# A change to a kernel

A Trainium2 kernel in raw Bass for eight cores. Each change is traced through the code before it is run; then its result is given, and at the end why.

## The inputs

From the reference program:

~~~python
kernel_name = 'mk_prb_d1_jaxref_4096_4121f2'
def setup_inputs(seed: int = 0):
    np.random.seed(seed)
    _w = jnp.asarray
    def _L0_attn_setup():
        import jax, jax.numpy as jnp
        import numpy as np
        EMB = 4096
        HEADS = 32
        SCALE = 4
        D = EMB // HEADS
        HKV = HEADS // SCALE
        B, S = (2, 2048)
        key = jax.random.key(seed)
        ks = jax.random.split(key, 7)
        std = 0.02
        return {'x': jax.random.normal(ks[0], (B, S, EMB), jnp.float32), 'Wq': jax.random.normal(ks[1], (EMB, D, HEADS), jnp.float32) * std, 'bq': jnp.zeros((D, HEADS), jnp.float32), 'Wk': jax.random.normal(ks[2], (EMB, D, HKV), jnp.float32) * std, 'bk': jnp.zeros((D, HKV), jnp.float32), 'Wv': jax.random.normal(ks[3], (EMB, D, HKV), jnp.float32) * std, 'bv': jnp.zeros((D, HKV), jnp.float32)}
    _L0_attn_in = _L0_attn_setup()
    def _L0_ffn_setup():
        import jax, jax.numpy as jnp
        import numpy as np
        LORA_RANK = 16
        LORA_ALPHA = 16
        LORA_SCALE = LORA_ALPHA / LORA_RANK
        key = jax.random.key(seed)
        k1, k2, k3, k4, k5 = jax.random.split(key, 5)
        B, S, D_IN, D_OUT, N_LORA, R = (8, 2048, 4096, 4096, 3, LORA_RANK)
        std = 1.0 / np.sqrt(D_IN)
        x = jax.random.normal(k1, (B, S, D_IN), dtype=jnp.float32)
        weight = jax.random.truncated_normal(k2, -3.0, 3.0, (D_OUT, D_IN), dtype=jnp.float32) * std
        bias = jax.random.normal(k3, (D_OUT,), dtype=jnp.float32) * 0.01
        lora_A = jax.random.normal(k4, (N_LORA, R, D_IN), dtype=jnp.float32) * std
        lora_B = jax.random.normal(k5, (N_LORA, D_OUT, R), dtype=jnp.float32) * 0.02
        lora_start_indices = jnp.arange(4, dtype=jnp.int64) * 2
        return {'x': x, 'weight': weight, 'bias': bias, 'lora_A': lora_A, 'lora_B': lora_B, 'lora_start_indices': lora_start_indices}
    _L0_ffn_in = _L0_ffn_setup()
    _d = {
        "L0_attn_x": _L0_attn_in["x"],
        "L0_attn_Wq": _L0_attn_in["Wq"],
        "L0_attn_bq": _L0_attn_in["bq"],
        "L0_attn_Wk": _L0_attn_in["Wk"],
        "L0_attn_bk": _L0_attn_in["bk"],
        "L0_attn_Wv": _L0_attn_in["Wv"],
        "L0_attn_bv": _L0_attn_in["bv"],
        "L0_ffn_weight": _L0_ffn_in["weight"],
        "L0_ffn_bias": _L0_ffn_in["bias"],
        "L0_ffn_lora_A": _L0_ffn_in["lora_A"],
        "L0_ffn_lora_B": _L0_ffn_in["lora_B"],
        "L0_ffn_lora_start_indices": _L0_ffn_in["lora_start_indices"],
    }
    _x0 = _d["L0_attn_x"]
    _d["L0_attn_x"] = jax.random.normal(jax.random.fold_in(jax.random.key(seed), 1), (2, 4096, 4096), dtype=_x0.dtype)
    del _x0
    return _d
~~~

## The kernel

This version passes the check below. Parts that the changes do not touch are left out, as marked.

~~~python
from contextlib import ExitStack
import numpy as np
import concourse.bass as bass
import concourse.mybir as mybir
from concourse.bass_utils import run_bass_kernel_spmd
F32 = mybir.dt.float32
BF16 = mybir.dt.bfloat16
I32 = mybir.dt.int32
AF = mybir.ActivationFunctionType
ALU = mybir.AluOpType
AX = mybir.AxisListType.X
P = 128
TPC = 1024
NT = 8
CH = 32
NH = 32
NB = 64
# ... lines 18 to 27 stand in the diff
    at_step = []
    ready_from = [31 + LAG + 2, 63 + LAG + 2]
    late_from = [64, 65]
    step_of = [-1] * (2 * NPRE)
    done = 2 * NPRE
    for n in range(STEPS + 1):
        upto = min(64, 2 * NPRE + (G0 + n * (G1 + G2) + G1) // 33) if n < STEPS else 64
        at_step.append(list(range(done, upto)))
        step_of += [n] * (upto - done)
        for u in range(done, upto):
            if n >= ready_from[u % 2]:
# ... lines 39 to 44 stand in the diff
    xr_d = nc.dram_tensor("xr", [64, P, 512], F32, kind="ExternalInput").ap()
    wall = nc.dram_tensor("wall", [48, P, 4096], F32, kind="ExternalInput").ap()
    wq_d = nc.dram_tensor("wq", [64, P, 2048], F32, kind="ExternalInput").ap()
    bk_d = nc.dram_tensor("bk", [P, 1024], F32, kind="ExternalInput").ap()
    bq_d = nc.dram_tensor("bq", [P, 32], F32, kind="ExternalInput").ap()
    bv_d = nc.dram_tensor("bv", [P, 8], F32, kind="ExternalInput").ap()
    fb_d = nc.dram_tensor("fb", [P, 32], F32, kind="ExternalInput").ap()
    ah_d = nc.dram_tensor("ah", [P, CH * 64], F32, kind="ExternalInput").ap()
# ... lines 53 to 55 left out
    cst_d = nc.dram_tensor("cst", [P, 40], F32, kind="ExternalInput").ap()
    id_d = nc.dram_tensor("ident", [P, P], F32, kind="ExternalInput").ap()
    out_d = nc.dram_tensor("out", [64, P, 512], F32, kind="ExternalOutput").ap()
    scr_q = nc.dram_tensor("scr_q", [TPC, 8, P], BF16, kind="Internal").ap()
    scr_k = nc.dram_tensor("scr_k", [TPC, 8, P], BF16, kind="Internal").ap()
    scr_b = nc.dram_tensor("scr_b", [8, P], F32, kind="Internal").ap()
    top = {"at": (nc.sbuf_base + 31) // 32 * 32}
    def put(name, cols, dt, at):
        return nc.alloc_sbuf_tensor_at(name, [P, cols], dt, offset=at)
    def region(size):
        at = top["at"]
# ... lines 67 to 69 left out
    xnT = put("xnT", CH * TPC, BF16, region(65536))
    ring_at = region(65536)
    ring = [put(f"w{i}", 4096, BF16, ring_at + 8192 * i) for i in range(8)]
    v_at = region(18432)
    vall = put("vall", TPC * 9, BF16, v_at)
# ... lines 75 to 77 left out
    xaT = put("xaT", TPC, BF16, region(2048))
    cst = put("cst_sb", 40, F32, region(160))
    maskM = put("maskM", 32, BF16, region(64))
    ident = put("ident_sb", P, BF16, region(256))
    ones = put("ones", P, BF16, region(256))
    bv = put("bv_sb", 8, F32, region(32))
    bq = put("bq_sb", 32, F32, region(128))
    bqs = put("bqs", 8, F32, region(32))
    fb = put("fb_sb", 32, F32, region(128))
    hm = put("hm", 1, F32, region(32))
# ... lines 88 to 98 left out
    mTs = put("mTs", P, BF16, region(256))
    rden = [put(f"rden{i}", 16, F32, region(64)) for i in range(2)]
    lo_at = region(16384)
# ... lines 102 to 107 stand in the diff
    xt = [put("xt0", 4096, F32, stage_at), put("xt1", 4096, F32, stage_at + 16384),
          put("xt2", 4096, F32, v_at)]
    xn = [put("xn0", 4096, BF16, ring_at + 8192 * 6), put("xn1", 4096, BF16, ring_at + 8192 * 7)]
    qpl = [put(f"qpl{i}", 512, BF16, stage_at + 1024 * i) for i in range(2)]
    kpl = [put(f"kpl{i}", 512, BF16, stage_at + 2048 + 1024 * i) for i in range(2)]
    qp2 = [put(f"qp2{i}", 512, BF16, stage_at + 4096 + 1024 * i) for i in range(2)]
# ... lines 114 to 119 stand in the diff
    with ctx:
        def sem(name):
            return ctx.enter_context(nc.semaphore(name))
        sc = ctx.enter_context(nc.psum_tensor("sc", [P, 2048], F32))
        hi = [ctx.enter_context(nc.psum_tensor(f"pb{i}", [P, 512], F32)) for i in range(4, 8)]
        def bank(i):
            return sc[:, 512 * i:512 * (i + 1)] if i < 4 else hi[i - 4][:]
        s_xl = [sem(f"xl{i}") for i in range(3)]
        s_xr = [sem(f"xr{i}") for i in range(3)]
        s_w = [sem(f"wl{i}") for i in range(8)]
# ... lines 130 to 139 stand in the diff
        s_nmr = sem("nmr")
        s_nD = sem("nD")
        s_sel = sem("sel")
# ... lines 143 to 151 stand in the diff
        s_rden = sem("rden")
        s_att = sem("att")
        s_fev = sem("fev")
        s_add = sem("add")
        s_ln, s_rstd = sem("ln"), sem("rstd")
# ... lines 157 to 162 stand in the diff
        s_kq = sem("kq")
        s_xa = sem("xa")
        s_v = sem("v")
        s_fu = sem("fu")
        s_S, s_ST, s_AV, s_mt = sem("S"), sem("ST"), sem("AV"), sem("mt")
# ... lines 168 to 173 stand in the diff
            for tt in range(NT):
                if tt >= 3:
                    sy.wait_ge(s_nD, tt - 2)
                sy.dma_start(out=xt[tt % 3][:, 0:2048],
                             in_=x_in[tt * P:(tt + 1) * P, 0:2048]).then_inc(s_xl[tt % 3], 16)
            for q in range(64):
                if q == 0:
                    sy.wait_ge(s_nD, 7)
                    sy.wait_ge(s_nA, 7)
                elif q == 2:
                    sy.wait_ge(s_nD, 8)
                    sy.wait_ge(s_nA, 8)
                elif q >= 4:
                    sy.wait_ge(s_qsum, q - 3)
                sy.dma_start(out=stage[q % 4][:], in_=wq_d[q]).then_inc(s_sg[q % 4], 16)
            def unit_turn(u):
# ... lines 190 to 237 stand in the diff
            for s in range(4):
                g.dma_start(out=ring[s][:], in_=wall[s]).then_inc(s_w[s], 16)
            g.wait_ge(s_xl[0], 48)
            g.wait_ge(s_xr[0], 48)
            g.dma_start(out=ring[4][:], in_=wall[4]).then_inc(s_w[4], 16)
            g.wait_ge(s_xl[1], 48)
            g.wait_ge(s_xr[1], 48)
            g.dma_start(out=ring[5][:], in_=wall[5]).then_inc(s_w[5], 16)
            for s in range(2, 4):
                g.wait_ge(s_tr, 32)
                g.dma_start(out=ring[4 + s][:], in_=wall[4 + s]).then_inc(s_w[4 + s], 16)
            for j in range(8):
                if j < 3:
                    g.wait_ge(s_pw, j + 1)
                else:
                    g.wait_ge(s_v, 2 * (j - 2))
                g.dma_start(out=ring[j % 3][:], in_=wall[8 + j]).then_inc(s_w[j % 3], 16)
                if j == 2:
                    g.dma_start(out=aall[:], in_=ah_d).then_inc(s_ab, 16)
                    g.dma_start(out=brow[0:64, :], in_=bh_d).then_inc(s_ab, 16)
                    g.dma_start(out=brow[64:128, :], in_=bh_d).then_inc(s_ab, 16)
            def add_attention(group, lo, hi):
                j, half = group[0] // 8, group[0] % 2
                g.wait_ge(s_att, hi // 16)
                for u in group:
                    g.wait_ge(s_js[u % NBUF], 16 * (u // NBUF + 1))
                dst = out_d.rearrange("(h x) p t -> x p h t", x=2)[half][:, group[0] // 2:group[-1] // 2 + 1,
                                                                        lo - 512 * half:hi - 512 * half]
                src = att[:, j * TPC + lo:j * TPC + hi].unsqueeze(1).broadcast_to([P, len(group), hi - lo])
# ... lines 267 to 285 stand in the diff
        def _(t):
            t.wait_ge(s_id, 16)
            def transposes(tt):
                t.wait_ge(s_nD, tt + 1)
                t.wait_ge(s_nA, tt + 1)
                for k in range(4):
                    if tt >= 1:
                        t.wait_ge(s_tev, 4 * (tt - 1) + k + 1)
                    dst = bank(k).bitcast(BF16)
# ... lines 295 to 298 left out
            def first_keys(tt, s):
                if s == 0 and tt >= 4:
                    t.wait_ge(s_kqev, tt - 3)
# ... lines 302 to 304 left out
                for c in range(8):
                    cc = 8 * s + c
                    mm = t.matmul(bank(4 + tt % 4), xnT[:, cc * TPC + tt * P:cc * TPC + (tt + 1) * P],
# ... lines 308 to 322 left out
            for s in range(4):
                t.wait_ge(s_w[4 + s], 16)
                for tt in range(NT):
                    if s == 0 and tt < 4:
                        t.wait_ge(s_tev, 32)
                    elif s == 0:
                        t.wait_ge(s_kqev, tt + 1)
                    for c in range(8):
                        cc = 8 * s + c
                        mm = t.matmul(bank(tt), xnT[:, cc * TPC + tt * P:cc * TPC + (tt + 1) * P],
                                      ring[4 + s][:, c * 512:(c + 1) * 512], start=(cc == 0), stop=(cc == 31))
                    if s == 3:
# ... lines 335 to 364 stand in the diff
                if i == 0:
                    if half == 0:
# ... lines 367 to 374 stand in the diff
                             start=(i == 0), stop=False)
                else:
                    if u == 0:
# ... lines 378 to 419 stand in the diff
                    nxt = next(ff, None)
                    if nxt is not None:
                        ff_matmul(*nxt)
            feed(G0)
            t.wait_ge(s_const, 3)
            for n in range(STEPS):
                if n < NB:
                    hh, i = n // 4, n % 4
                    if i == 0:
                        t.wait_ge(s_ql[hh % 2], 16 * (hh // 2 + 1))
# ... lines 430 to 436 stand in the diff
                        t.wait_ge(s_max, n)
                    for g in range(4):
                        rows = slice(32 * g, 32 * g + 32)
                        t.matmul(bank(g), qpl[hh % 2][rows, i * P:(i + 1) * P],
                                 kblk[hh % 2][rows, i * 512:(i + 1) * 512], start=True, stop=True).then_inc(s_S, 1)
                feed(G1)
                if n % 8 == 7 and n < NB:
                    t.wait_ge(s_max, n + 1)
                    if n >= LAG + 3:
                        t.wait_ge(s_att, n - LAG - 2)
                    t.transpose(bank(4 + n % 2).bitcast(BF16)[:, 512:512 + P], mbuf[(n // 8) % 2][:],
                                ident[:]).then_inc(s_mt, 1)
                b = n - LAG
                if 0 <= b < NB:
                    hh, i = b // 4, b % 4
                    if i == 0:
                        t.wait_ge(s_k2[hh % 2], 16 * (hh // 2 + 1))
# ... lines 454 to 459 left out
                    for g in range(4):
                        rows = slice(32 * g, 32 * g + 32)
                        t.matmul(bank(g), kp2[hh % 2][rows, i * P:(i + 1) * P],
                                 qblk[hh % 2][rows, i * 512:(i + 1) * 512], start=True, stop=False)
                    for g in range(4):
                        rows = slice(32 * g, 32 * g + 32)
# ... lines 466 to 468 left out
                if 0 <= b < NB:
# ... lines 470 to 474 left out
                    for a in range(16):
                        tok = 16 * b + a
                        av = t.matmul(bank(4 + b % 2)[:, 9 * a:9 * a + 9], ex[b % 2][:, a * P:(a + 1) * P],
                                      vall[:, tok * 9:tok * 9 + 9], start=True, stop=True)
                    av.then_inc(s_AV, 1)
                feed(G2)
            feed(33 * 64)
        @block.scalar
        def _(a):
            for tt in range(3):
# ... lines 485 to 495 stand in the diff
                                .rearrange("(s p) j d -> p s (j d)", s=2),
                                in_=qkv[e % 4][:].rearrange("p (s w) -> p s w", s=2)).then_inc(s_qkst[e % 4], 16)
            for tt in range(NT):
# ... lines 499 to 501 left out
                a.activation(lnv[:], mv[tt % 2][:, 1:2], AF.Ln, bias=epsc[:, 0:1]).then_inc(s_ln, 1)
                a.wait_ge(s_ln, tt + 1)
                if tt >= 2:
                    a.wait_ge(s_nD, tt - 1)
                a.activation(rst[tt % 2][:, 0:1], lnv[:], AF.Exp, scale=-0.5).then_inc(s_rstd, 1)
# ... lines 507 to 510 left out
                a.activation(xn[tt % 2][:, 2048:4096], xt[tt % 3][:, 2048:4096], AF.Identity,
                             bias=rst[tt % 2][:, 1:2], scale=rst[tt % 2][:, 0:1]).then_inc(s_nA, 1)
                if tt + 3 < NT:
# ... lines 514 to 516 left out
                    if tt == 0:
# ... lines 518 to 522 left out
                        a.dma_start(out=lsi[:], in_=lsi_d).then_inc(s_small, 16)
                        a.dma_start(out=bsel[:], in_=bsel_d).then_inc(s_small, 16)
                for k in range(4):
                    a.wait_ge(s_tr, 4 * tt + k + 1)
                    a.activation(xnT[:].rearrange("p (c t) -> p c t", t=TPC)[:, 8 * k:8 * k + 8, tt * P:(tt + 1) * P],
                                 bank(k).bitcast(BF16).rearrange("p (c t) -> p c t", t=P),
                                 AF.Copy).then_inc(s_tev, 1)
# ... lines 530 to 533 left out
                if tt == 3:
                    kq_store(0)
                if tt >= 3:
                    kq_store(tt - 2)
            a.wait_ge(s_bqst, 16)
# ... lines 539 to 610 stand in the diff
                    if c == 4:
                        v.wait_ge(s_xr[tt % 3], 16 * (tt // 3 + 1))
                    st = v.bn_stats(bst[tt % 2][:, 6 * c:6 * c + 6], xt[tt % 3][:, 512 * c:512 * (c + 1)])
# ... lines 614 to 619 left out
                v.scalar_tensor_tensor(rst[tt % 2][:, 1:2], mv[tt % 2][:, 0:1], -1.0, rst[tt % 2][:, 0:1],
                                       ALU.mult, ALU.mult).then_inc(s_nmr, 1)
# ... lines 622 to 624 left out
                v.tensor_scalar(xn[tt % 2][:, 0:2048], xt[tt % 3][:, 0:2048], rst[tt % 2][:, 0:1],
                                rst[tt % 2][:, 1:2], ALU.mult, ALU.add).then_inc(s_nD, 1)
                if tt == 4:
                    v.wait_ge(s_small, 96)
                    v.reduce_sum(bqs[:], bq[:].rearrange("p (j r) -> p j r", r=4), axis=AX).then_inc(s_bqs, 1)
                    v.tensor_copy(maskM[:], cst[:, 4:36]).then_inc(s_const, 1)
                    v.tensor_copy(lsif[:], lsi[:]).then_inc(s_sel, 1)
                    v.wait_ge(s_sel, 1)
                    v.tensor_scalar(cle[:], lsif[:], bsel[:, 0:1], None, ALU.is_le).then_inc(s_sel, 1)
                    v.wait_ge(s_sel, 2)
                    v.reduce_sum(nle[:], cle[:], axis=AX).then_inc(s_sel, 1)
# ... lines 636 to 646 stand in the diff
                v.wait_ge(s_sg[q % 4], 16 * (q // 4 + 1))
                v.tensor_tensor(stage[q % 4][:, 0:1024], stage[q % 4][:, 0:1024], stage[q % 4][:, 1024:2048],
                                ALU.add).then_inc(s_qpair, 1)
            def q_sum(q):
# ... lines 651 to 653 left out
                elif q < 32 and c == 0:
                    v.wait_ge(s_kq, 16)
                elif c == 0:
                    v.wait_ge(s_kq, 20 if s < 2 else 24)
                v.wait_ge(s_qpair, q + 1)
                v.tensor_tensor(ring[4 + s][:, c * 512:(c + 1) * 512], stage[q % 4][:, 0:512],
                                stage[q % 4][:, 512:1024], ALU.add).then_inc(s_qsum, 1)
            def q_weights(lo, hi):
                q_pair(lo)
                for q in range(lo, hi):
# ... lines 664 to 715 stand in the diff
                    v.wait_ge(s_S, 16 * (hh - 1))
                out = kblk[hh % 2][:].rearrange("p (i u e) -> p i u e", i=4, u=4)
                src = kpl[hh % 2][:].rearrange("p (i e) -> p i e", i=4)
                for u in range(4):
                    kb = v.tensor_scalar(out[:, :, u, :], src, cst[:, u:u + 1], None, ALU.mult)
                kb.then_inc(s_kB, 1)
            def q_block(hh):
                v.wait_ge(s_q2[hh % 2], 16 * (hh // 2 + 1))
                if hh >= 2:
                    v.wait_ge(s_ST, 16 * (hh - 1))
                out = qblk[hh % 2][:].rearrange("p (i u d) -> p i u d", i=4, u=4)
                src = qp2[hh % 2][:].rearrange("p (i d) -> p i d", i=4)
                for u in range(4):
                    qb = v.tensor_scalar(out[:, :, u, :], src, cst[:, u:u + 1], None, ALU.mult)
                qb.then_inc(s_qB, 1)
            def m_block(hh):
                if hh >= 2:
# ... lines 733 to 739 stand in the diff
                                mTs[:].unsqueeze(1).broadcast_to([P, 16, P]),
                                maskM[:, off:off + 16].unsqueeze(2).broadcast_to([P, 16, P]),
                                ALU.mult).then_inc(s_M, 1)
            k_block(0)
            for n, mine in enumerate(at_step):
                if n < NB:
                    tile = n // 8
                    if n % 8 == 0 and tile >= 2:
                        v.wait_ge(s_mt, tile - 1)
                    v.wait_ge(s_S, 4 * (n + 1))
                    v.reduce_max(mbuf[tile % 2][:].rearrange("p (g i u) -> p i g u", g=4, i=8)[:, n % 8],
                                 sc[:].rearrange("p (g u e) -> p g u e", g=4, u=4), axis=AX).then_inc(s_max, 1)
                    if n % 8 == 7:
                        v.wait_ge(s_mt, tile + 1)
                        v.tensor_copy(mTs[:], bank(4 + n % 2).bitcast(BF16)[:, 512:512 + P]).then_inc(s_mTs, 1)
# ... lines 755 to 773 left out
def _host_layout(inputs):
# ... lines 775 to 784 left out
    la = f32("L0_ffn_lora_A").reshape(48, CH, P).transpose(2, 1, 0)
    ah = np.zeros((P, CH, 64), np.float32)
# ... lines 787 to 791 left out
    cst = np.zeros((P, 40), np.float32)
    for u in range(4):
# ... lines 794 to 799 stand in the diff
        "wall": wall,
        "wq": np.ascontiguousarray(wqr),
        "bk": np.ascontiguousarray(np.broadcast_to(bk, (P, 1024))),
        "bq": np.ascontiguousarray(f32("L0_attn_bq").reshape(P, 32)),
        "bv": np.ascontiguousarray(f32("L0_attn_bv").reshape(P, 8)),
        "fb": np.ascontiguousarray(f32("L0_ffn_bias").reshape(P, 32)),
        "ah": np.ascontiguousarray(ah.reshape(P, CH * 64)),
        "bh": bh,
        "lsi": np.ascontiguousarray(np.broadcast_to(lsi, (P, 4))),
        "cst": cst,
# ... lines 810 to 829 left out
~~~

## The check

Each version is built for the chip and then run in the instruction-level simulator with its race detector on. The run must end, and the outputs must be finite and agree with the reference within bounds. A version can fail by a data race, a semaphore race, a deadlock, NaN or inf, wrong values, a read of memory that it has not written, or a refusal by the build. The simulator fills memory that was never written with NaN and refuses most reads of bytes that still belong to an earlier tile.

## Change 1, to the kernel above

~~~diff
--- before.py
+++ after.py
@@ -18,10 +18,13 @@
 LAG = 9
 STEPS = NB + LAG + 1
 NPRE = 6
-G0, G1, G2 = 44, 12, 9
+G0, G1, G2 = 88, 13, 8
 NBUF = 4
 VB = (0, 6)
 QB = 2
+XB = 0
+NQ = 64
+NSTREAM = 7 * 64 + 64 + 66 * NPRE
 QSCALE = float(np.float32(1.0) / np.float32(np.sqrt(np.float32(128.0))))
 EPS = 1e-5
 def step_plan():
@@ -39,6 +42,10 @@
                 late_from[u % 2] = min(late_from[u % 2], u)
         done = upto
     return at_step, late_from, step_of
+def fed(q):
+    return (q * NSTREAM) // NQ
+def loads(u):
+    return len([w for w in range(2 * NPRE, u + 1) if w % NBUF == u % NBUF])
 def build():
     nc = bass.Bass("TRN2", target_bir_lowering=False)
     x_in = nc.dram_tensor("x_in", [TPC, 4096], F32, kind="ExternalInput").ap()
@@ -102,6 +109,8 @@
     aall = put("aall", CH * 64, BF16, lo_at)
     bkb = put("bkb", 1024, F32, lo_at + 4096)
     bqb = put("bqb", 1024, F32, lo_at + 8192)
+    bqt = put("bqt", 1024, BF16, lo_at + 4096)
+    bq3 = put("bq3", 1024, BF16, lo_at + 6144)
     qkv = [put(f"qkev{i}", 512, BF16, lo_at + 12288 + 1024 * i) for i in range(4)]
     ex = [put(f"ex{i}", 2048, BF16, lo_at + 4096 * i) for i in range(2)]
     mblk = [put(f"mblk{i}", 2048, BF16, lo_at + 8192 + 4096 * i) for i in range(2)]
@@ -114,6 +123,7 @@
     kp2 = [put(f"kp2{i}", 512, BF16, stage_at + 6144 + 1024 * i) for i in range(2)]
     kblk = [put(f"kblk{i}", 2048, BF16, stage_at + 8192 + 4096 * i) for i in range(2)]
     qblk = [put(f"qblk{i}", 2048, BF16, stage_at + 16384 + 4096 * i) for i in range(2)]
+    qk1 = [put(f"k1ev{i}", 512, BF16, ring_at + 8192 * 3 + 1024 * i) for i in range(8)]
     att = put("att", 8 * TPC, F32, ring_at + 8192 * 4)
     jb = [put(f"jb{i}", 512, F32, ring_at + 8192 * 3 + 2048 * i) for i in range(NBUF)]
     ctx = ExitStack()
@@ -130,10 +140,12 @@
         s_sg = [sem(f"sg{i}") for i in range(4)]
         s_id, s_small, s_bk, s_bqst, s_bqb, s_ab = [sem(x) for x in ("id", "small", "bkl", "bqst", "bql", "ab")]
         s_qkst = [sem(f"qkst{i}") for i in range(4)]
+        s_k1st = sem("k1st")
         s_ql, s_kl, s_q2, s_k2 = [[sem(f"{x}{i}") for i in range(2)] for x in ("ql", "kl", "q2l", "k2l")]
         s_jl = [sem(f"jl{i}") for i in range(NBUF)]
         s_js = [sem(f"js{i}") for i in range(NBUF)]
         s_acc = sem("acc")
+        s_xacc = sem("xacc")
         s_bst = sem("bst")
         s_mv = sem("mv")
         s_eps = sem("eps")
@@ -143,9 +155,9 @@
         s_bqs = sem("bqs")
         s_const = sem("const")
         s_kqev = sem("kqev")
+        s_bq3 = sem("bq3")
         s_qpair = sem("qpair")
         s_qsum = sem("qsum")
-        s_xaev = sem("xaev")
         s_kB, s_qB, s_M = sem("kB"), sem("qB"), sem("M")
         s_max = sem("max")
         s_mTs = sem("mTs")
@@ -157,6 +169,9 @@
         s_nA = sem("nA")
         s_tev = sem("tev")
         s_vev = sem("vev")
+        s_qev = sem("qev")
+        s_xaev = sem("xaev")
+        s_eev = sem("eev")
         s_exp = sem("exp")
         s_tr = sem("tr")
         s_pw = sem("pw")
@@ -168,6 +183,8 @@
         at_step, late_from, step_of = step_plan()
         late = [u >= late_from[u % 2] for u in range(64)]
         adds = [sum(late[:u + 1]) for u in range(64)]
+        def fev(u):
+            return u - 2 * NPRE + 1
         block = ctx.enter_context(nc.Block())
         @block.sync
         def _(sy):
@@ -190,48 +207,20 @@
                 if late[u]:
                     sy.wait_ge(s_add, adds[u])
                 else:
-                    sy.wait_ge(s_fev, u + 1)
+                    sy.wait_ge(s_fev, fev(u))
                 sy.dma_start(out=out_d[u], in_=jb[u % NBUF][:]).then_inc(s_js[u % NBUF], 16)
                 w = u + NBUF - 1
                 if NBUF <= w < 64:
                     sy.wait_ge(s_js[w % NBUF], 16 * (w // NBUF))
                     sy.dma_start(out=jb[w % NBUF][:], in_=xr_d[w]).then_inc(s_jl[w % NBUF], 16)
-            def s_side(hh):
-                sy.wait_ge(s_qkst[hh // 4], 128)
-                sy.wait_ge(s_qkst[hh // 2 % 4], 64)
-                if hh == 0:
-                    sy.wait_ge(s_qsum, 64)
-                if hh >= 2:
-                    sy.wait_ge(s_S, 16 * (hh - 1))
-                    sy.wait_ge(s_kB, hh - 1)
-                rows = slice(64 * hh, 64 * hh + 64)
-                sy.dma_start(out=kpl[hh % 2][:].rearrange("p (i d) -> p i d", i=4),
-                             in_=scr_k[rows].rearrange("(i a) j d -> (a j) i d", i=4)).then_inc(s_kl[hh % 2], 16)
-                sy.dma_start(out=qpl[hh % 2][:].rearrange("p (i d) -> p i d", i=4),
-                             in_=scr_q[rows].rearrange("(i a) j d -> (a j) i d", i=4)).then_inc(s_ql[hh % 2], 16)
-            def st_side(hh):
-                if hh >= 2:
-                    sy.wait_ge(s_ST, 16 * (hh - 1))
-                    sy.wait_ge(s_qB, hh - 1)
-                rows = slice(64 * hh, 64 * hh + 64)
-                sy.dma_start(out=qp2[hh % 2][:].rearrange("p (i d) -> p i d", i=4),
-                             in_=scr_q[rows].rearrange("(i a) j d -> (a j) i d", i=4)).then_inc(s_q2[hh % 2], 16)
-                sy.dma_start(out=kp2[hh % 2][:].rearrange("p (i d) -> p i d", i=4),
-                             in_=scr_k[rows].rearrange("(i a) j d -> (a j) i d", i=4)).then_inc(s_k2[hh % 2], 16)
-            s_side(0)
-            s_side(1)
-            st_side(0)
-            for n, mine in enumerate(at_step):
-                if n % 4 == 0 and 2 <= n // 4 + 1 < 16:
-                    s_side(n // 4 + 1)
-                if (n - LAG + 4) % 4 == 0 and 1 <= (n - LAG + 4) // 4 < 16:
-                    st_side((n - LAG + 4) // 4)
+            for mine in at_step:
                 for u in mine:
                     unit_turn(u)
             for i in range(NBUF):
                 sy.wait_ge(s_js[i], 16 * (64 // NBUF))
             parts = [{u // 8 for u in range(half, 64, 2) if not late[u]} for half in range(2)]
-            sy.wait_ge(s_acc, 16 * (len(parts[0]) + 3 * len(parts[1])))
+            sy.wait_ge(s_acc, 16 * (len(parts[0]) + 2 * len(parts[1])))
+            sy.wait_ge(s_xacc, 16 * (2 * NPRE // 4))
         @block.gpsimd
         def _(g):
             g.dma_start(out=ident[:], in_=id_d).then_inc(s_id, 16)
@@ -267,19 +256,34 @@
                 g.dma_start(out=dst, in_=src, accum_op=ALU.add).then_inc(s_acc, 16)
             groups = [[[u for u in range(8 * j + half, 8 * j + 8, 2) if not late[u]] for j in range(8)]
                       for half in range(2)]
+            def add_residuals(k):
+                for i in range(NBUF):
+                    g.wait_ge(s_js[i], 16 * (k + 1))
+                g.dma_start(out=out_d[4 * k:4 * k + 4].rearrange("u p t -> p u t"),
+                            in_=xr_d[4 * k:4 * k + 4].rearrange("u p t -> p u t"),
+                            accum_op=ALU.add).then_inc(s_xacc, 16)
             adds_due = [(44, grp, 0, 512) for grp in groups[0] if grp]
-            for due, lo, hi in ((60, 512, 768), (68, 768, 896), (STEPS, 896, TPC)):
+            for due, lo, hi in ((60, 512, 768), (STEPS, 768, TPC)):
                 adds_due += [(due, grp, lo, hi) for grp in groups[1] if grp]
+            residuals = list(range(2 * NPRE // 4))
             for h in range(NH):
                 m = 8 + h
                 if h < 3:
                     g.wait_ge(s_v, 2 * (6 + h))
                 else:
                     g.wait_ge(s_fu, 2 * (h - 2))
+                if h == NPRE + 1:
+                    g.wait_ge(s_qsum, NQ)
                 g.dma_start(out=ring[m % 3][:], in_=wall[16 + h]).then_inc(s_w[m % 3], 16)
-                for _ in range(2 if h >= 3 else 0):
-                    if adds_due and step_of[2 * h - 5] >= adds_due[0][0]:
-                        add_attention(*adds_due.pop(0)[1:])
+                now = step_of[2 * h - 5] if h >= 3 else -1
+                if now >= 0 and residuals:
+                    add_residuals(residuals.pop(0))
+                room = 2048
+                while adds_due and now >= adds_due[0][0] and room > 0:
+                    due, grp, lo, hi = adds_due.pop(0)
+                    g.wait_ge(s_xacc, 16 * (2 * NPRE // 4))
+                    add_attention(grp, lo, hi)
+                    room -= len(grp) * (hi - lo)
             for due, grp, lo, hi in adds_due:
                 add_attention(grp, lo, hi)
         @block.tensor
@@ -335,30 +339,31 @@
                         mm.then_inc(s_kq, 1)
                     elif tt == NT - 1:
                         mm.then_inc(s_pw, 1)
-            def adapters():
-                t.wait_ge(s_ab, 48)
-                for c in range(CH):
-                    lo = 64 * (c % 2)
-                    for half in range(2):
-                        if c == 0:
-                            t.wait_ge(s_kqev, 13 + half)
-                        mm = t.matmul(bank(4 + half)[lo:lo + 64, :], aall[:, c * 64:(c + 1) * 64],
-                                      xnT[:, c * TPC + half * 512:c * TPC + (half + 1) * 512],
-                                      start=(c < 2), stop=(c >= 30))
-                mm.then_inc(s_xa, 1)
-            def value_head(j):
-                t.wait_ge(s_w[j % 3], 16 * (2 + j // 3))
-                for half in range(2):
-                    b = VB[j % 2] + half
+            def value_matmul(j, half, c):
+                b = VB[j % 2] + half
+                if c == 0:
+                    if half == 0:
+                        t.wait_ge(s_w[j % 3], 16 * (2 + j // 3))
                     if j < 2:
                         t.wait_ge(s_kqev, 9 + b)
                     else:
                         t.wait_ge(s_vev, 2 * (j - 2) + half + 1)
-                    for c in range(CH):
-                        mm = t.matmul(bank(b), ring[j % 3][:, c * P:(c + 1) * P],
-                                      xnT[:, c * TPC + half * 512:c * TPC + (half + 1) * 512],
-                                      start=(c == 0), stop=(c == CH - 1))
+                mm = t.matmul(bank(b), ring[j % 3][:, c * P:(c + 1) * P],
+                              xnT[:, c * TPC + half * 512:c * TPC + (half + 1) * 512],
+                              start=(c == 0), stop=(c == CH - 1))
+                if c == CH - 1:
                     mm.then_inc(s_v, 1)
+            def adapter_matmul(c, half):
+                if c == 0 and half == 0:
+                    t.wait_ge(s_ab, 48)
+                if c == 0:
+                    t.wait_ge(s_vev, 12 + half + 1)
+                lo = 64 * (c % 2)
+                mm = t.matmul(bank(XB + half)[lo:lo + 64, :], aall[:, c * 64:(c + 1) * 64],
+                              xnT[:, c * TPC + half * 512:c * TPC + (half + 1) * 512],
+                              start=(c < 2), stop=(c >= 30))
+                if c == CH - 1 and half == 1:
+                    mm.then_inc(s_xa, 1)
             def ff_matmul(u, i):
                 h, half = u // 2, u % 2
                 slot = (8 + h) % 3
@@ -367,8 +372,10 @@
                         t.wait_ge(s_w[slot], 16 * (2 + (8 + h) // 3))
                     if u < 2:
                         t.wait_ge(s_vev, 15 + u)
+                    elif u - 2 < 2 * NPRE:
+                        t.wait_ge(s_eev, u - 1)
                     else:
-                        t.wait_ge(s_fev, u - 1)
+                        t.wait_ge(s_fev, fev(u - 2))
                 if i < CH:
                     t.matmul(bank(6 + half), ring[slot][:, i * P:(i + 1) * P],
                              xnT[:, i * TPC + half * 512:i * TPC + (half + 1) * 512],
@@ -378,42 +385,45 @@
                         t.wait_ge(s_xaev, 2)
                     t.matmul(bank(6 + half), brow[:, h * P:(h + 1) * P],
                              xaT[:, half * 512:(half + 1) * 512], start=False, stop=True).then_inc(s_fu, 1)
-            def query_pair(sb):
-                for pr in range(4):
-                    if sb == 0 and pr < 2:
-                        t.wait_ge(s_kqev, 11 + pr)
-                    elif sb == 0:
-                        t.wait_ge(s_xaev, pr - 1)
+            def query_matmuls(q):
+                sb, k = q // 16, q % 16
+                if k == 0:
+                    t.wait_ge(s_bq3, 4)
+                    for pr in range(4):
+                        if sb == 0:
+                            t.wait_ge(s_kqev, 11 + pr)
+                        else:
+                            t.wait_ge(s_qev, 4 * (sb - 1) + pr + 1)
+                        t.matmul(bank(QB + pr), ones[0:3, :],
+                                 bq3[0:3, sb * 256:(sb + 1) * 256].unsqueeze(1).broadcast_to([3, 2, 256]),
+                                 start=True, stop=False)
+                t.wait_ge(s_qsum, q + 1)
+                for half in range(2):
+                    c = 2 * k + half
+                    at = (k % 8) * 512 + half * 256
+                    for tt in range(NT):
+                        pr, side = tt // 2, tt % 2
+                        mm = t.matmul(bank(QB + pr)[:, side * 256:side * 256 + 256],
+                                      xnT[:, c * TPC + tt * P:c * TPC + (tt + 1) * P],
+                                      ring[4 + 2 * (sb % 2) + k // 8][:, at:at + 256],
+                                      start=False, stop=(c == CH - 1 and side == 1))
+                        if c == CH - 1 and side == 1:
+                            mm.then_inc(s_kq, 1)
+            for half in range(2):
+                for c in range(CH):
+                    value_matmul(0, half, c)
+            values = [(j, half, c) for j in range(1, 8) for half in range(2) for c in range(CH)]
+            inner = [(c, half) for c in range(CH) for half in range(2)]
+            early = [(u, i) for u in range(2 * NPRE) for i in range(33)]
+            for q in range(NQ):
+                query_matmuls(q)
+                for m in range(fed(q), fed(q + 1)):
+                    if m < 448:
+                        value_matmul(*values[m])
+                    elif m < 512:
+                        adapter_matmul(*inner[m - 448])
                     else:
-                        t.wait_ge(s_kqev, 16 + 4 * (sb - 1) + pr + 1)
-                    for side in range(2):
-                        tt = 2 * pr + side
-                        for c in range(CH):
-                            if tt == 0 and c % 16 == 0:
-                                t.wait_ge(s_qsum, 16 * sb + 8 * (c // 16 + 1))
-                            at = (c // 2 % 8) * 512 + (c % 2) * 256
-                            mm = t.matmul(bank(QB + pr)[:, side * 256:side * 256 + 256],
-                                          xnT[:, c * TPC + tt * P:c * TPC + (tt + 1) * P],
-                                          ring[4 + 2 * (sb % 2) + c // 16][:, at:at + 256],
-                                          start=(c == 0), stop=(c == CH - 1))
-                    mm.then_inc(s_kq, 1)
-            def early_units(lo, hi):
-                for u in range(lo, hi):
-                    for i in range(33):
-                        ff_matmul(u, i)
-            for j in range(4):
-                value_head(j)
-            adapters()
-            query_pair(0)
-            value_head(4)
-            value_head(5)
-            query_pair(1)
-            value_head(6)
-            value_head(7)
-            early_units(0, 6)
-            query_pair(2)
-            early_units(6, 2 * NPRE)
-            query_pair(3)
+                        ff_matmul(*early[m - 512])
             ff = iter([(u, i) for u in range(2 * NPRE, 64) for i in range(33)])
             def feed(count):
                 for _ in range(count):
@@ -430,7 +440,7 @@
                         t.wait_ge(s_kB, hh + 1)
                     if n == 0:
                         t.wait_ge(s_vev, 16)
-                        t.wait_ge(s_kqev, 32)
+                        t.wait_ge(s_qev, 16)
                     elif n > LAG:
                         t.wait_ge(s_exp, n - LAG)
                     else:
@@ -485,11 +495,15 @@
                 a.dma_start(out=xt[tt][:, 2048:4096],
                             in_=x_in[tt * P:(tt + 1) * P, 2048:4096]).then_inc(s_xr[tt], 16)
             def kq_store(e):
-                a.wait_ge(s_kqev, e + 1)
+                if e < 16:
+                    a.wait_ge(s_kqev, e + 1)
+                else:
+                    a.wait_ge(s_qev, e - 15)
                 if e < 16:
                     tt, b = e % 8, e // 8
+                    src, done = (qkv[e % 4], s_qkst[e % 4]) if e < 8 else (qk1[tt], s_k1st)
                     a.dma_start(out=scr_k[tt * P:(tt + 1) * P, 4 * b:4 * b + 4, :],
-                                in_=qkv[e % 4][:].rearrange("p (j d) -> p j d", j=4)).then_inc(s_qkst[e % 4], 16)
+                                in_=src[:].rearrange("p (j d) -> p j d", j=4)).then_inc(done, 16)
                 else:
                     pr, sb = e % 4, (e - 16) // 4
                     a.dma_start(out=scr_q[pr * 256:(pr + 1) * 256, 2 * sb:2 * sb + 2, :]
@@ -539,72 +553,125 @@
             a.dma_start(out=bqb[:], in_=scr_b.rearrange("j d -> (j d)").partition_broadcast(P)).then_inc(s_bqb, 16)
             for e in range(6, 16):
                 kq_store(e)
-            a.wait_ge(s_kq, 8)
-            for k in range(4):
-                a.dma_start(out=jb[k][:], in_=xr_d[k]).then_inc(s_jl[k], 16)
-            def value_evac(j):
+            def value_evac(j, half):
+                if j == 0 and half == 0:
+                    a.wait_ge(s_nD, 6)
+                    a.wait_ge(s_small, 96)
+                a.wait_ge(s_v, 2 * j + half + 1)
+                dst = vall[:, half * 512 * 9:(half + 1) * 512 * 9].rearrange("p (t n) -> p t n", n=9)[:, :, j]
+                a.activation(dst, bank(VB[j % 2] + half), AF.Identity,
+                             bias=bv[:, j:j + 1]).then_inc(s_vev, 1)
+            def adapter_evac():
+                a.wait_ge(s_sel, 4)
+                a.wait_ge(s_xa, 1)
                 for half in range(2):
-                    if j == 0 and half == 0:
-                        a.wait_ge(s_nD, 6)
-                        a.wait_ge(s_small, 96)
-                    a.wait_ge(s_v, 2 * j + half + 1)
-                    dst = vall[:, half * 512 * 9:(half + 1) * 512 * 9].rearrange("p (t n) -> p t n", n=9)[:, :, j]
-                    a.activation(dst, bank(VB[j % 2] + half), AF.Identity,
-                                 bias=bv[:, j:j + 1]).then_inc(s_vev, 1)
-            for j in range(4):
-                value_evac(j)
-            for e in range(16, 20):
-                kq_store(e)
-            value_evac(4)
-            value_evac(5)
-            for e in range(20, 24):
-                kq_store(e)
-            value_evac(6)
-            value_evac(7)
-            def early_turn(u):
-                a.wait_ge(s_fev, u + 1)
+                    a.activation(xaT[:, half * 512:(half + 1) * 512], bank(XB + half), AF.Identity,
+                                 scale=hm[:, 0:1]).then_inc(s_xaev, 1)
+            def early_unit(u):
+                h, half = u // 2, u % 2
+                a.wait_ge(s_fu, u + 1)
+                if u < NBUF:
+                    a.wait_ge(s_k1st, 128)
+                else:
+                    a.wait_ge(s_js[u % NBUF], 16 * (u // NBUF))
+                a.activation(jb[u % NBUF][:], bank(6 + half), AF.Identity, bias=fb[:, h:h + 1]).then_inc(s_eev, 1)
+                a.wait_ge(s_eev, u + 1)
                 a.dma_start(out=out_d[u], in_=jb[u % NBUF][:]).then_inc(s_js[u % NBUF], 16)
                 w = u + NBUF - 1
-                if w >= NBUF:
+                if w >= 2 * NPRE:
                     a.wait_ge(s_js[w % NBUF], 16 * (w // NBUF))
                     a.dma_start(out=jb[w % NBUF][:], in_=xr_d[w]).then_inc(s_jl[w % NBUF], 16)
-            for u in range(6):
-                early_turn(u)
-            for e in range(24, 28):
+            def query_evac(e):
+                a.wait_ge(s_qkst[e % 4], 16 * (e // 4 - 2))
+                a.wait_ge(s_kq, e + 1)
+                a.activation(qkv[e % 4][:], bank(QB + e % 4), AF.Copy).then_inc(s_qev, 1)
+            value_evac(0, 0)
+            value_evac(0, 1)
+            ends = [(32 * k + 32, k) for k in range(14)] + [(512, 14)]
+            ends += [(512 + 33 * (u + 1), 15 + u) for u in range(2 * NPRE)]
+            stored = sb = 0
+            for end, k in ends:
+                if sb < 3 and fed(16 * sb + 15) < end:
+                    for e in range(16 + 4 * sb, 20 + 4 * sb):
+                        query_evac(e)
+                    sb += 1
+                if k < 14:
+                    value_evac(1 + k // 2, k % 2)
+                elif k == 14:
+                    adapter_evac()
+                else:
+                    early_unit(k - 15)
+                if stored < sb:
+                    for e in range(16 + 4 * stored, 20 + 4 * stored):
+                        kq_store(e)
+                    stored += 1
+            for e in range(28, 32):
+                query_evac(e)
                 kq_store(e)
-            for u in range(6, 2 * NPRE):
-                early_turn(u)
-            for e in range(28, 32):
-                kq_store(e)
+            def s_side(hh):
+                a.wait_ge(s_qkst[hh // 4], 96)
+                a.wait_ge(s_qkst[hh // 2 % 4], 32)
+                a.wait_ge(s_k1st, 128)
+                if hh == 0:
+                    a.wait_ge(s_qsum, NQ)
+                if hh >= 2:
+                    a.wait_ge(s_S, 16 * (hh - 1))
+                    a.wait_ge(s_kB, hh - 1)
+                rows = slice(64 * hh, 64 * hh + 64)
+                a.dma_start(out=kpl[hh % 2][:].rearrange("p (i d) -> p i d", i=4),
+                            in_=scr_k[rows].rearrange("(i a) j d -> (a j) i d", i=4)).then_inc(s_kl[hh % 2], 16)
+                a.dma_start(out=qpl[hh % 2][:].rearrange("p (i d) -> p i d", i=4),
+                            in_=scr_q[rows].rearrange("(i a) j d -> (a j) i d", i=4)).then_inc(s_ql[hh % 2], 16)
+            def st_side(hh):
+                if hh >= 2:
+                    a.wait_ge(s_ST, 16 * (hh - 1))
+                    a.wait_ge(s_qB, hh - 1)
+                rows = slice(64 * hh, 64 * hh + 64)
+                a.dma_start(out=qp2[hh % 2][:].rearrange("p (i d) -> p i d", i=4),
+                            in_=scr_q[rows].rearrange("(i a) j d -> (a j) i d", i=4)).then_inc(s_q2[hh % 2], 16)
+                a.dma_start(out=kp2[hh % 2][:].rearrange("p (i d) -> p i d", i=4),
+                            in_=scr_k[rows].rearrange("(i a) j d -> (a j) i d", i=4)).then_inc(s_k2[hh % 2], 16)
+            s_side(0)
+            s_side(1)
+            st_side(0)
+            s_side(2)
+            s_side(3)
             for b in range(NB):
                 a.wait_ge(s_ST, 4 * (b + 1))
-                if b == 0:
-                    a.wait_ge(s_kqev, 32)
                 if b >= 2:
                     a.wait_ge(s_AV, b - 1)
                 a.activation(ex[b % 2][:], sc[:], AF.Exp, scale=QSCALE).then_inc(s_exp, 1)
+                if b % 4 == 3 and (b + 13) // 4 < 16:
+                    s_side((b + 13) // 4)
+                if b % 4 == 0 and (b + 4) // 4 < 16:
+                    st_side((b + 4) // 4)
         @block.vector
         def _(v):
             v.memset(epsc[:], EPS).then_inc(s_eps, 1)
             v.memset(ones[:], 1.0).then_inc(s_const, 1)
-            def kq_evac(e):
+            def key_evac(e):
                 tt, b = e % 8, e // 8
-                src = bank(4 + tt % 4 if e < 8 else tt if e < 16 else QB + e % 4)
+                src, dst = (bank(4 + tt % 4), qkv[tt % 4]) if b == 0 else (bank(tt), qk1[tt])
                 if e == 0:
                     v.wait_ge(s_bk, 16)
-                if e == 16:
-                    v.wait_ge(s_bqb, 16)
-                if e >= 4:
-                    v.wait_ge(s_qkst[e % 4], 16 * (e // 4))
+                if 4 <= e < 8:
+                    v.wait_ge(s_qkst[e % 4], 16)
+                elif e == 8:
+                    v.wait_ge(s_kq, 8)
                 v.wait_ge(s_kq, e + 1)
-                if e < 16:
-                    v.tensor_tensor(qkv[e % 4][:], src, bkb[:, b * 512:(b + 1) * 512], ALU.add).then_inc(s_kqev, 1)
-                else:
-                    sb = (e - 16) // 4
-                    v.tensor_tensor(qkv[e % 4][:].rearrange("p (s w) -> p s w", s=2),
-                                    src.rearrange("p (s w) -> p s w", s=2),
-                                    bqb[:, sb * 256:(sb + 1) * 256].unsqueeze(1).broadcast_to([P, 2, 256]),
-                                    ALU.add).then_inc(s_kqev, 1)
+                v.tensor_tensor(dst[:], src, bkb[:, b * 512:(b + 1) * 512], ALU.add).then_inc(s_kqev, 1)
+            def split_query_biases():
+                v.wait_ge(s_bqb, 16)
+                v.wait_ge(s_kqev, 16)
+                v.tensor_copy(bqt[0:3, :], bqb[0:3, :]).then_inc(s_bq3, 1)
+                v.wait_ge(s_bq3, 1)
+                v.scalar_tensor_tensor(bqb[0:3, :], bqt[0:3, :], cst[0:3, 37:38], bqb[0:3, :],
+                                       ALU.mult, ALU.add).then_inc(s_bq3, 1)
+                v.wait_ge(s_bq3, 2)
+                v.tensor_copy(bqt[0:3, :], bqb[0:3, :]).then_inc(s_bq3, 1)
+                v.wait_ge(s_bq3, 3)
+                v.scalar_tensor_tensor(bq3[0:3, :], bqt[0:3, :], cst[0:3, 38:39], bqb[0:3, :],
+                                       ALU.mult, ALU.add).then_inc(s_bq3, 1)
             for tt in range(NT):
                 v.wait_ge(s_xl[tt % 3], 16 * (tt // 3 + 1))
                 for c in range(8):
@@ -636,11 +703,11 @@
                     v.wait_ge(s_sel, 3)
                     v.tensor_scalar(hm[:], cst[:, 36:37], nle[:, 0:1], None, ALU.is_equal).then_inc(s_sel, 1)
                 if tt == 3:
-                    kq_evac(0)
+                    key_evac(0)
                 if tt >= 3:
-                    kq_evac(tt - 2)
-            kq_evac(6)
-            kq_evac(7)
+                    key_evac(tt - 2)
+            key_evac(6)
+            key_evac(7)
             v.wait_ge(s_nA, 6)
             v.memset(vall[:].rearrange("p (t n) -> p t n", n=9)[:, :, 8], 1.0).then_inc(s_const, 1)
             def q_pair(q):
@@ -664,52 +731,27 @@
                     if q + 1 < hi:
                         q_pair(q + 1)
                     q_sum(q)
-            def xa_evac():
-                v.wait_ge(s_sel, 4)
-                v.wait_ge(s_xa, 1)
-                for half in range(2):
-                    v.tensor_scalar(xaT[:, half * 512:(half + 1) * 512], bank(4 + half), hm[:, 0:1], None,
-                                    ALU.mult).then_inc(s_xaev, 1)
             def unit(u):
                 h, half = u // 2, u % 2
                 v.wait_ge(s_fu, u + 1)
-                v.wait_ge(s_jl[u % NBUF], 16 * (u // NBUF + 1))
+                v.wait_ge(s_jl[u % NBUF], 16 * loads(u))
                 v.scalar_tensor_tensor(jb[u % NBUF][:], bank(6 + half), fb[:, h:h + 1], jb[u % NBUF][:],
                                        ALU.add, ALU.add).then_inc(s_fev, 1)
                 if late[u]:
-                    v.wait_ge(s_fev, u + 1)
+                    v.wait_ge(s_fev, fev(u))
                     v.wait_ge(s_att, 32 * (half + 1))
                     j = h // 4
                     v.tensor_tensor(jb[u % NBUF][:], jb[u % NBUF][:],
                                     att[:, j * TPC + half * 512:j * TPC + (half + 1) * 512],
                                     ALU.add).then_inc(s_add, 1)
-            q_weights(0, 6)
+            q_weights(0, 4)
             for e in range(8, 12):
-                kq_evac(e)
-            q_weights(6, 7)
+                key_evac(e)
+            q_weights(4, 5)
             for e in range(12, 16):
-                kq_evac(e)
-            q_weights(7, 19)
-            xa_evac()
-            at = 19
-            for e, to in ((16, 21), (17, 22), (18, 24), (19, 26), (20, 33), (21, 34), (22, 35), (23, 36)):
-                q_weights(at, to)
-                at = to
-                kq_evac(e)
-            for u, to in enumerate((42, 43, 45, 46, 47, 48)):
-                q_weights(at, to)
-                at = to
-                unit(u)
-            for e, to in ((24, 49), (25, 50), (26, 51), (27, 52)):
-                q_weights(at, to)
-                at = to
-                kq_evac(e)
-            for u in range(6, 2 * NPRE):
-                q_weights(at, at + 2)
-                at += 2
-                unit(u)
-            for e in range(28, 32):
-                kq_evac(e)
+                key_evac(e)
+            split_query_biases()
+            q_weights(5, NQ)
             def k_block(hh):
                 v.wait_ge(s_kl[hh % 2], 16 * (hh // 2 + 1))
                 if hh >= 2:
@@ -733,7 +775,7 @@
                     v.wait_ge(s_ST, 16 * (hh - 1))
                 if hh < 2:
                     for i in range(4):
-                        v.wait_ge(s_qkst[i], 128)
+                        v.wait_ge(s_qkst[i], 96)
                 v.wait_ge(s_mTs, hh // 2 + 1)
                 off = 16 * (hh % 2)
                 v.tensor_tensor(mblk[hh % 2][:].rearrange("p (w d) -> p w d", d=P),
@@ -794,6 +836,8 @@
         cst[:, u] = (p // 8) % 4 == u
     for w in range(32):
         cst[:, 4 + w] = -1.0 * (p % 32 == w)
+    cst[1:3, 37] = -1.0
+    cst[2, 38] = -1.0
     cst[:, 36] = np.where(p % 64 < 48, (p % 64) // 16 + 2, -1)
     lsi = np.asarray(inputs["L0_ffn_lora_start_indices"], np.int32).reshape(1, 4)
     return {
~~~

### Trace

**Step 1. Hunks in order.**
- Constants: G0, G1, G2 go from 44, 12, 9 to 88, 13, 8. XB, NQ=64 and NSTREAM=448+64+396=908 are new.
- `fed(q)` and `loads(u)` are added.
- `bqt` and `bq3` lie over `bkb`. `qk1` (8 × 1024 B) lies over ring[3], which also holds the four `jb`.
- Semaphores `s_k1st`, `s_xacc`, `s_bq3`, `s_qev` and `s_eev` are added. `fev(u)=u-11` is added.
- Sync: `s_side` and `st_side` leave for the scalar queue, and the final waits change.
- GpSimd: `add_residuals`, new attention-add dues, and a wait on `s_qsum` at h=7.
- PE: values, adapters and early units are interleaved with queries. Query bias becomes a K=3 matmul. `ff_matmul` waits on `s_eev` or `s_fev`.
- PE step 0 waits on `s_qev` 16.
- Scalar: evacuates values, adapters, queries and early units, and issues the head loads.
- Vector: evacuates keys, splits biases, sums q weights; the early `unit` calls are removed.
- `m_block` waits for 96 instead of 128. The host adds cst columns 37 and 38.

**Step 2. Shared bytes in lo_at.** `bkb` is lo_at+4096..8191, `bqt` takes the first half and `bq3` the second. The last reader of `bkb` is `key_evac(15)`. `v.wait_ge(s_kqev, 16)` precedes the first write of `bqt`, so this closes. `bqb` is read after `v.wait_ge(s_bqb, 16)`.

The arithmetic: row 0 keeps b and rounds to hi. Rows 1 and 2 become b−hi, and row 2 then loses the bf16 value of that. The three rows sum back to b, and each same-engine read has its `s_bq3` wait. `cst` has 40 columns, and the vector queue passed `s_small` 96 at tt=4.

**Step 3. Who writes `ones` before its new read?** `v.memset(ones[:], 1.0)` is nearly the first vector instruction. PE waits on `s_bq3` 4, raised much later by the same queue. The Trainium skill's PSUM page calls that queue strict FIFO and says engine-attached updates fire on completion. `ones[0:3, :]` and `bq3[0:3, ...]` both start at partition 0, and the output is [128, 512], one bank.

**Step 4. qk1 and jb in ring[3].** ring[3] holds wall[3], read by the first keys. `elif e == 8: v.wait_ge(s_kq, 8)` lies before the first `qk1` write. The early units write `jb` after `s_k1st` 128, which is 8 stores × 16. For u=4, the wait is `s_js[0]` 16, the store of u=0. For u=11, it is `s_js[3]` 32, the stores of 3 and 7.

Residual loads begin with w=12 at u=9, after `s_js[0]` 48 (units 0, 4, 8). `loads(12)=1` and `loads(16)=2`, so the `s_jl` counts match.

**Step 5. Query banks.** Queries use banks 2 to 5. With sb=0, pair pr waits `s_kqev` 11+pr, which is the evacuation of e=10+pr from bank 2+pr. The bias matmul has start=True over the whole bank; later matmuls have start=False and accumulate into both halves. The one increment per pair comes at c=31, side 1, so `s_kq` reaches 20, 24, 28, 32, as `query_evac(e)` expects with e+1. Adapters on banks 0 and 1 wait `s_vev` 13 and 14, the evacuations of value head 6.

**Step 6. Can the interleaved PE stream and the scalar order lock?** fed(15)=212, fed(31)=439, fed(47)=666.
- sb=0: the first end above 212 is 224, so `query_evac(16..19)` is placed before that value evacuation. PE at q=16 needs `s_qev` 1 to 4, available after q=15.
- sb=1: the first end above 439 is 448; the next evacuations need `s_qkst` 48, and `kq_store(16..19)` has been issued.
- sb=2: the first end above 666 is 677 (unit 4). Unit 5 starts at m=677 and needs `s_eev` 4, from unit 3, evacuated earlier.
- Last: q=63 is followed by m=893..907, which ends unit 11, after which scalar does `early_unit(11)` and `query_evac(28..31)`.

The vector queue's sums wait only for `s_kq` 20 and 24 from PE. No cycle here.

**Step 7. The scalar head loads.** `s_side(0)` waits `s_qkst` 96: two key stores and four query stores per slot give 6 × 16=96. The same figure in `m_block` is right.

**Step 8. The larger G0: does `feed(88)` fit before step 0?** `ff` starts at `range(2 * NPRE, 64)`, so at u=12, with 33 matmuls per unit. Items 0 to 32 are u=12, 33 to 65 are u=13, and 66 to 87 are the first 22 of u=14.
- u=12, i=0: u−2=10 < 12, so `s_eev` 11, from scalar `early_unit(10)`. Met.
- u=13, i=0: `s_eev` 12, from `early_unit(11)`. Met.
- u=14, i=0: u−2=12 is not below 12, so the branch is `t.wait_ge(s_fev, fev(u - 2))`, with fev(12)=1.

With G0=44 only u=12 and eleven matmuls of u=13 were issued here, so this wait did not arise.

**Step 9. Who raises `s_fev` to 1?** Only `unit` on the vector queue has `.then_inc(s_fev, 1)`; the early units now raise `s_eev`. The diff removes the vector queue's early `unit` calls. After `q_weights(5, NQ)` the vector queue goes to `k_block(0)` and then `for n, mine in enumerate(at_step)`.

At n=0, printed without a gap, comes `v.wait_ge(s_S, 4 * (n + 1))`, that is `s_S` ≥ 4, then `reduce_max`. Any unit of `mine` follows it. at_step[0] has upto=12+(88+13)//33=15, so units 12, 13 and 14 belong to that step. Lines 755 to 773 are left out, but they come after this wait in the queue.

**Step 10. Who raises `s_S` to 4?** Only the PE matmuls `.then_inc(s_S, 1)` in the step loop, which stand after `feed(G0)`. PE is stopped inside `feed(G0)` at item 66 on `s_fev` ≥ 1, and the vector queue is stopped at `s_S` ≥ 4. Could PE skip ahead? MATMULs run in program order, and the wait sits in PE's own stream. Could another queue raise either one? No printed line does. The two wait for each other for ever.

**Step 11. Remaining places.** GpSimd at h=7 waits `s_qsum` 64, which is met, so the weights of u=14 arrive and do not alter the cycle. `add_residuals` waits for store counts 16, 32, 48 before each accumulate; its first call needs h=9 and `s_fu` 14, which the two complete units 12 and 13 give. It raises neither semaphore of the cycle. `s_xacc` ends at 48, matching sync's last wait.

**Step 12. Weighing.** The bias split, buffer overlays and interleaving hold in the printed lines. The cycle of steps 8 to 10 is independent of timing: PE awaits unit 12's evacuation, which the vector queue places behind step 0's scores, which PE issues after the feed. No race or wrong read was found earlier. The forecast is a hang before the first scores.

Verdict before the run: it deadlocks (chance of passing: 4 in 100).

### Result

The version deadlocked.

~~~text
DeadlockException: Deadlock detected!
simulate(): machine quiescent with 5 timeline(s) still parked — deadlock:
  Core 0: DVE waits for PE, PE waits for DVE.
  Core 0: DVE is stuck at I-8955 (EventSemaphore, just before kernel.py:792): S (Sem183) is 0 and must be >= 4. PE I-3841 (Matmult, kernel.py:450) would add 1, but comes 28 instructions after I-3813, where PE is stuck; 255 more instructions would add to it.
  Core 0: PE is stuck at I-3813 (EventSemaphore, just before kernel.py:380): fev (Sem166) is 0 and must be >= 1. DVE I-8959 (TensorScalarPtr, kernel.py:738) would add 1, but comes 4 instructions after I-8955, where DVE is stuck; 51 more instructions would add to it.
  Core 0: ACT is stuck at I-8140 (EventSemaphore, just before kernel.py:621): S (Sem183) is 0 and must be >= 16. PE I-3841 (Matmult, kernel.py:450) would add 1, but comes 28 instructions after I-3813, where PE is stuck; 255 more instructions would add to it.
  Core 0: SP is stuck at I-273 (EventSemaphore, just before kernel.py:211): fev (Sem166) is 0 and must be >= 1. DVE I-8959 (TensorScalarPtr, kernel.py:738) would add 1, but comes 4 instructions after I-8955, where DVE is stuck; 51 more instructions would add to it.
  Core 0: PL is stuck at I-543 (EventSemaphore, just before kernel.py:277): fu (Sem182) is 14 and must be >= 16. PE I-3855 (Matmult, kernel.py:386) would add 1, but comes 42 instructions after I-3813, where PE is stuck; 49 more instructions would add to it.
~~~

## Trying a fix

Steps 8 to 10 found this: PE I-3813 waits for fev (0, needs 1) inside `feed(G0)`, and DVE I-8955 for S (0, needs 4). ACT, SP and PL follow. A repair must end the opening feed before unit 14: 66 items, two units of 33.

~~~diff
--- before.py
+++ after.py
@@ -19,5 +19,5 @@
 STEPS = NB + LAG + 1
 NPRE = 6
-G0, G1, G2 = 88, 13, 8
+G0, G1, G2 = 66, 13, 8
 NBUF = 4
 VB = (0, 6)
~~~

With 66 the opening feed ends with unit 13; unit 14 starts after the step-0 scores, so the vector queue can run `reduce_max` and evacuate unit 12. `at_step[0]` becomes units 12 and 13, both complete. In later steps, the evacuation that a started unit needs is planned at least one step earlier. The new schedule shifts the late units and attention adds; the head loads behind `s_S` have not yet run, and could still hide a fault. Chance of passing: 83 in 100.

The patched version passed the check.

The run confirms that G0 = 66 clears the lock and that the head loads behind `s_S` finish; the patched version was not run on a chip. It cures the fault, giving up the opening feed's 22 matmuls of unit 14. "A repair must end the opening feed before unit 14" is too strong: G0 = 88 could stay if `unit(12)` ran before the vector queue's wait on `s_S`, with its store and step plan moved to match.

## Why change 1 failed

The deciding rule comes from the code: two in-order queues lock when each has a wait standing ahead of the increment that the other needs. With G0=44 the opening feed ended eleven matmuls into unit 13, which needed only the evacuation of unit 11, made before the step loop. A chip would hang too; the Trainium skill's page on debugging hangs names unsatisfiable semaphore waits as a cause.

The trace in hindsight. The forecast of a hang was right, and steps 8 to 10 decided it.

Step 6 is false in "wait only for `s_kq` 20 and 24 from PE": the printed branch `elif q < 32 and c == 0` waits for `s_kq` 16, and the branch before it is left out. Its conclusion holds, since 16 is reached by the second key pass, and the run got past the query phase.

Step 9 placed the step loop's `unit` calls in left-out lines; the failing run settles this, putting the `fev` increment 4 instructions after the stuck DVE wait. Step 11's GpSimd count is confirmed by `fu` at 14. The patched version, which changes G0 alone, ran to the end, so the check found no second fault in the rest of the change at that value of G0.

To carry over. When a count of prefetched matmuls before a loop is raised, divide it by the unit length and check that every bank-reuse wait reached inside it is met by an evacuation that stands in its own queue ahead of that queue's first wait for matmuls issued after the prefetch.
